# A change to a kernel

A Trainium2 kernel in raw Bass. Each change is traced through the code before it is run; then its result is given, and at the end why.

## The inputs

From the reference program:

~~~python
kernel_name = 'mk_gnn_preln_d2_gnn_r8_896af3'
_drawn_inputs = setup_inputs
def setup_inputs(seed: int=0):
    np.random.seed(seed)
    _w = jnp.asarray
    def _rec_inputs():
        import jax
        import jax.numpy as jnp
        _gk = jax.random.key(seed)
        x = -8.776e-05 + 1 * jax.random.normal(jax.random.fold_in(_gk, 1), (1250, 512), jnp.float32)
        _s = jax.random.randint(jax.random.fold_in(_gk, 2), (20000,), 0, 1250, jnp.int32)
        _d = jax.random.randint(jax.random.fold_in(_gk, 3), (20000,), 0, 1250, jnp.int32)
        _loop = jnp.arange(1250, dtype=jnp.int32)
        src = jnp.concatenate([_s, _d, _loop])
        dst = jnp.concatenate([_d, _s, _loop])
        _o = jnp.argsort(dst, stable=True)
        src = src[_o]
        dst = dst[_o]
        edge_weight = jax.random.uniform(jax.random.fold_in(_gk, 13), (41250,), jnp.float32, 0.0, 0.999998)
        return (x, src, dst, edge_weight)
    x, src, dst, edge_weight = _rec_inputs()
    def _L0_gnn_setup():
        import jax, jax.numpy as jnp
        import numpy as np
        N_NODES = 1250
        N_EDGES = 20000
        D_FEAT = 512
        OUT_CH = 512
        key = jax.random.key(seed)
        k1, k2, k3, k4 = jax.random.split(key, 4)
        x = jax.random.normal(k1, (N_NODES, D_FEAT), dtype=jnp.float32)
        edge_index = jax.random.randint(k2, (N_EDGES, 2), 0, N_NODES, dtype=jnp.int64)
        W = jax.random.normal(k3, (OUT_CH, 2 * D_FEAT), dtype=jnp.float32) / np.sqrt(2 * D_FEAT)
        b = jax.random.normal(k4, (OUT_CH,), dtype=jnp.float32) * 0.01
        return {'x': x, 'edge_index': edge_index, 'num_local_nodes': N_NODES, 'W': W, 'b': b}
    _L0_gnn_all = _L0_gnn_setup()
    _L0_gnn_in = {k: v for k, v in _L0_gnn_all.items() if k in ('W', 'b')}
    del _L0_gnn_all
    def _L1_gnn_setup():
        import jax, jax.numpy as jnp
        import numpy as np
        N_NODES = 12500
        N_EDGES = 50000
        IN_FT = 512
        OUT_FT = 512
        key = jax.random.key(seed)
        k_feat, k_ei, k_ew, k_w, k_a = jax.random.split(key, 5)
        feat = jax.random.normal(k_feat, (N_NODES, IN_FT), dtype=jnp.float32)
        edge_index = jax.random.randint(k_ei, (2, N_EDGES), 0, N_NODES, dtype=jnp.int64)
        edge_weight = jax.random.uniform(k_ew, (N_EDGES,), dtype=jnp.float32)
        bound = float(np.sqrt(6.0 / (IN_FT + OUT_FT)))
        W = jax.random.uniform(k_w, (OUT_FT, IN_FT), dtype=jnp.float32, minval=-bound, maxval=bound)
        alpha = jnp.array(0.25, dtype=jnp.float32)
        return {'feat': feat, 'edge_index': edge_index, 'edge_weight': edge_weight, 'num_nodes': N_NODES, 'W': W, 'alpha': alpha}
    _L1_gnn_all = _L1_gnn_setup()
    _L1_gnn_in = {k: v for k, v in _L1_gnn_all.items() if k in ('W', 'alpha')}
    del _L1_gnn_all
    return {'x': x, 'src': src, 'dst': dst, 'edge_weight': edge_weight, 'L0_gnn_W': _L0_gnn_in['W'], 'L0_gnn_b': _L0_gnn_in['b'], 'L1_gnn_W': _L1_gnn_in['W'], 'L1_gnn_alpha': _L1_gnn_in['alpha']}
def setup_inputs(seed=0):
    import zlib
    import numpy as np
    out = dict(_drawn_inputs(seed))
    spreads = {}
    factors = {'L0_gnn_b': 3.811}
    for name, (base, spread) in spreads.items():
        noise = np.random.default_rng([zlib.crc32(name.encode()), seed]).standard_normal(out[name].shape)
        drawn = base * np.exp(spread * noise) if base else spread * noise
        out[name] = jnp.asarray(drawn.astype(out[name].dtype))
    for name, factor in factors.items():
        out[name] = (out[name] * factor).astype(out[name].dtype)
    return out
~~~

## The kernel

This version passes the check below. Parts that the changes do not touch are left out, as marked.

~~~python
from contextlib import ExitStack
import concourse.bass as bass
from concourse import mybir
ALU = mybir.AluOpType
ACT = mybir.ActivationFunctionType
AX = mybir.AxisListType
F32 = mybir.dt.float32
F32R = mybir.dt.float32r
BF16 = mybir.dt.bfloat16
F16 = mybir.dt.float16
I32 = mybir.dt.int32
U16 = mybir.dt.uint16
# ... lines 13 to 17 left out
NBLK = N // BN
NBKT = NBLK * NBLK
EROWS = 125
ECOLS = E // EROWS
# ... lines 22 to 25 left out
NBP = NBLK // 2
NMIX = NBLK * NBP
MGRP = -(-NMIX // GRP)
# ... lines 29 to 42 left out
CHUNK = 66
NCHUNK = ECOLS // CHUNK
PICK = 7
NPICK = -(-NBKT // PICK)
HCOLS = 11
KINDS = ["AADADADADAVDADAADADADAADADADVADAD" * 2] * (NCHUNK - 1) + ["DAADVADADAV" * 6]
PE_COLS = [(k, c) for k in range(NCHUNK) for c in range(CHUNK) if KINDS[k][c] != "D"]
DMA_COLS = [(k, c) for k in range(NCHUNK) for c in range(CHUNK) if KINDS[k][c] == "D"]
FIRST = [sum(at < k for at, _ in PE_COLS) for k in range(NCHUNK + 1)]
ACT_BEFORE = [sum(KINDS[k][c] == "A" for k, c in PE_COLS[:q]) for q in range(len(PE_COLS))]
DVE_BEFORE = [sum(KINDS[k][c] == "V" for k, c in PE_COLS[:q]) for q in range(len(PE_COLS))]
BATCH = 14
BATCHES_OF = [range(k * BATCH, len(DMA_COLS), 2 * BATCH) for k in range(2)]
SENT = [sum(min(BATCH, len(DMA_COLS) - n) for n in BATCHES_OF[k]) for k in range(2)]
# ... lines 57 to 63 stand in the diff
UNROLL = 4
TURNS = (NGRP - 4) // UNROLL
REST = 2 + TURNS * UNROLL
KC = D // P
# ... lines 68 to 71 left out
IN_RANGE = "the offsets come from counts of started blocks and buckets, 1 to 10 or 100 by construction"
assert EROWS * ECOLS == E and NCHUNK * CHUNK == ECOLS and ECOLS % HCOLS == 0 and CHUNK % 2 == 0
assert 2 * NCHUNK == NBLK and UNROLL % 2 == 0 and GRP % 2 == 0 and NT * TILE <= 2 * MID_SLOT < UPPER
def build(nc, x, src, dst, edge_weight, w0, b0, w1, alpha, out):
    rows_dram = nc.dram_tensor("edge_rows", [2, AGRP, GRP * P], BF16).ap()
    table_dram = nc.dram_tensor("edge_table", [1 + P * NT, TABLE_FIELDS], F32).ap()
    with ExitStack() as top:
        def sb(name, shape, dt, scope=top, side="left"):
            return scope.enter_context(nc.sbuf_tensor(name, shape, dt, side=side))
        def sem(name):
            return top.enter_context(nc.semaphore(name))
        S = sb("S", [P, NBLK, D], F32)
        ident = sb("ident", [P, P], F32)
# ... lines 85 to 105 left out
        with ExitStack() as early:
            w_in = sb("w_in", [P, KC, 2 * D], F32, early, "right")
            zeros = sb("zeros", [P, NT, TABLE_FIELDS], F32, early, "right")
            def early_sb(name, shape, dt):
                return sb(name, shape, dt, early, "right")
            ones = early_sb("ones", [P, P], F32)
            before = early_sb("before", [P, P], F32)
            same_col = early_sb("same_col", [HCOLS * NBLK, HCOLS], F32)
            same_blk = early_sb("same_blk", [HCOLS * NBLK, NBLK], F32)
            masked = early_sb("masked", [HCOLS * NBLK, NBLK, HCOLS], F32)
            by_col = early_sb("by_col", [HCOLS * NBLK, NBLK], F32)
            spread_sum = early_sb("spread_sum", [HCOLS * NBLK, NBLK, NBLK], F32)
            zt = early_sb("zt", [EROWS, NBKT], F32)
            tiles_of = early_sb("tiles_of", [EROWS, NBKT], F32)
            tiles_to = early_sb("tiles_to", [EROWS, NBKT], F32)
# ... lines 121 to 132 stand in the diff
        scope_ab = ExitStack()
        a_hi = sb("a_hi", [BN, NBLK * D], F32R, scope_ab, "right")
        a_lo = sb("a_lo", [BN, NBLK * D], F32R, scope_ab, "right")
        b_hi = sb("b_hi", [BN, NBLK * D], F32R, scope_ab, "right")
        b_lo = sb("b_lo", [BN, NBLK * D], F32R, scope_ab, "right")
        with ExitStack() as scope:
            def sb1(name, shape, dt, where=scope):
                return sb(name, shape, dt, where)
# ... lines 141 to 153 left out
            with ExitStack() as ranks:
                hot = sb1("hot", [EROWS + 3, NBKT, CHUNK], BF16, ranks)
            with ExitStack() as back:
# ... lines 157 to 159 left out
                started = sb1("started", [NBKT, PURE], F32, back)
                odd = sb1("odd", [P, MIXC], F32, back)
                spare_d = sb1("spare_d", [P, NT], F32, back)
            hot_room = sb1("hot_room", [P, NBKT * CHUNK], BF16)
            weight_all = raw[:, :, W_AT]
            iota = sb1("iota", [P, NT + 1], F32)
# ... lines 166 to 176 stand in the diff
            row_no = sb1("row_no", [EROWS, ECOLS], I32)
            mix_no = sb1("mix_no", [EROWS, ECOLS], F32)
            in_mix = sb1("in_mix", [EROWS, CHUNK], BF16)
            bkt_small = sb1("bkt_small", [NBKT, 8], F32)
            w0T = [sb1(f"w0T_{part}", [P, 2 * KC, D], F32R) for part in ("hi", "lo")]
# ... lines 182 to 184 left out
            h1T = [sb1(f"h1T_{part}", [P, KC, BN + 1], F32R) for part in ("hi", "lo")]
# ... lines 186 to 190 left out
            total_ps = psum[0:EROWS, 1, 0:NBKT]
            base_col_ps = psum[0:NBKT, 1, 128:129]
            HALF = CHUNK // 2
            def count_ps(k):
                return [psum[0:NBLK, bank, 0:HALF * NBLK] for bank in ((0, 2) if k == 1 else (4, 5))]
# ... lines 196 to 200 left out
            x_in = [sem(f"x_in{part}") for part in range(2)]
            w_loaded = sem("w_loaded")
            small_in = sem("small_in")
            consts = sem("consts")
# ... lines 205 to 221 left out
            started_ready = sem("started_ready")
            tables_ps = sem("tables_ps")
            counted = sem("counted")
# ... lines 225 to 231 stand in the diff
            slot_bases = sem("slot_bases")
            rows_in = sem("rows_in")
            hot_made = sem("hot_made")
            prefixed = sem("prefixed")
            planes_clear = sem("planes_clear")
            picked = sem("picked")
# ... lines 238 to 263 left out
            with nc.Block() as block:
                @block.sync
                def _(sp):
                    for rows in SPLIT:
                        sp.dma_start(src_i[rows], src.rearrange("(p c) -> p c", p=EROWS)[rows]).then_inc(src_in, 16)
                    for part, blocks in enumerate(X_PARTS):
                        for rows in SPLIT:
                            sp.dma_start(S[rows, blocks], x.rearrange("(b p) d -> p b d", p=BN)[rows, blocks]).then_inc(x_in[part], 16)
                        if part == 0:
                            sp.dma_start(w_in[:], w0.rearrange("(o p) i -> p o i", p=P)).then_inc(w_loaded, 16)
                    sp.dma_start(bias_row[:], b0.rearrange("(a d) -> a d", a=1)).then_inc(small_in, 16)
                    sp.dma_start(alpha_t[:], alpha.rearrange("(a d) -> a d", a=1).to_broadcast([P, 1])).then_inc(small_in, 16)
# ... lines 276 to 290 stand in the diff
                    sp.dma_start(raw.rearrange("p t f -> p (t f)"),
                                 table_dram[1:1 + P * NT].rearrange("(p t) f -> p (t f)", p=P)).then_inc(table_in, 16)
                    sp.wait_ge(table_in, 16)
                    sp.wait_ge(small_in, 32)
                @block.gpsimd
                def _(pool):
                    steps = [0]
                    def own(ins):
                        steps[0] += 1
                        ins.then_inc(pool_own, 1)
                        pool.wait_ge(pool_own, steps[0])
                    pool.iota(iota[:], [[1, NT + 1]], base=0, channel_multiplier=0,
                              allow_small_or_imprecise_dtypes=True).then_inc(consts, 1)
                    own(pool.memset(ones[:], 1.0))
                    pool.affine_select(out=ident[:], in_=ones[:], compare_op=ALU.is_equal, fill=0.0, base=0,
                                       pattern=[[-1, P]], channel_multiplier=1).then_inc(consts, 1)
                    own(pool.affine_select(out=before[:], in_=ones[:], compare_op=ALU.is_gt, fill=0.0, base=0,
                                           pattern=[[1, P]], channel_multiplier=-1))
# ... lines 309 to 316 stand in the diff
                              allow_small_or_imprecise_dtypes=True).then_inc(consts, 1)
                    pool.tensor_copy(ones_r[:], ones[0:2, :]).then_inc(ones_row_r, 1)
                    own(pool.memset(all_one, 1.0))
                    own(pool.tensor_scalar(t1, n_bkt, -(NBLK - 1) / 2, 1.0 / NBLK, ALU.add, ALU.mult))
                    own(pool.tensor_scalar(t2, t1, MAGIC, None, ALU.add))
                    own(pool.tensor_scalar(t3, t2, -MAGIC, -float(NBLK), ALU.add, ALU.mult))
                    own(pool.tensor_tensor(t1, n_bkt, t3, ALU.add))
                    own(pool.tensor_scalar(t2, t1, -1.0, 1.0, ALU.mult, ALU.add))
                    own(pool.tensor_scalar(src_start, t2, 0.0, None, ALU.max))
                    pool.tensor_scalar(dst_coef, src_start, -float(NBLK), 1.0, ALU.mult, ALU.add).then_inc(table_coef, 1)
# ... lines 327 to 330 left out
                    pool.tensor_tensor(fields[:, :, CODE_AT + 2], weight[:], fields[:, :, CODE_AT + 1],
                                       ALU.subtract).then_inc(fields_ready, 1)
                    pool.wait_ge(small_in, 32)
                    own(pool.tensor_copy(bias_part[0][:], bias_row[:]))
                    own(pool.tensor_tensor(bias_part[1][:], bias_row[:], bias_part[0][:].bitcast(F32), ALU.subtract))
# ... lines 336 to 339 left out
                    for n, (k, at) in enumerate(DMA_COLS):
                        c = k * CHUNK + at
# ... lines 342 to 351 left out
                    pool.tensor_tensor(weight_l[:], weight_all, weight_h[:].bitcast(F32), ALU.subtract)
                @block.vector
                def _(dve):
                    steps = [0]
                    def own(ins):
                        steps[0] += 1
                        ins.then_inc(vstep, 1)
                        dve.wait_ge(vstep, steps[0])
                    def hot_of_block(k, s):
                        cols = slice(k * CHUNK, (k + 1) * CHUNK)
                        dve.tensor_tensor(hot[0:EROWS, s * NBLK:(s + 1) * NBLK, :], dig_d[:, :, cols],
# ... lines 363 to 391 stand in the diff
                        cols = slice(k * CHUNK, (k + 1) * CHUNK)
# ... lines 393 to 399 stand in the diff
                        own(dve.tensor_scalar(quotient, slot[:], -(TILE - 1) / 2, 1.0 / TILE, ALU.add, ALU.mult))
                        own(dve.tensor_scalar(whole, quotient, MAGIC, -MAGIC, ALU.add, ALU.add))
                        own(dve.tensor_tensor(after, whole, upper, ALU.subtract))
                        dve.scalar_tensor_tensor(out=at, in0=whole, scalar=-float(TILE), in1=slot[:], op0=ALU.mult, op1=ALU.add)
                        dve.tensor_scalar(in_mix[:], after, float(MID_TILE), None, ALU.is_equal)
                        own(dve.scalar_tensor_tensor(out=tile, in0=after, scalar=float(MID_TILE), in1=whole, op0=ALU.is_le, op1=ALU.add))
                        own(dve.copy_predicated(tile, in_mix[:].bitcast(U16), mix_no[:, cols]))
                        dve.scalar_tensor_tensor(out=row_no[:, cols], in0=at, scalar=float(NT), in1=tile, op0=ALU.mult,
                                                 op1=ALU.add).then_inc(slots_ready, 1)
                    def column(q):
                        k, at = PE_COLS[q]
                        r = q % RING
                        c = k * CHUNK + at
# ... lines 413 to 418 left out
                        else:
                            shape = [EROWS, PIECES, TILE]
                            dve.scalar_tensor_tensor(out=lane_piece[r][:], in0=iota[0:EROWS, 0:TILE].unsqueeze(1).to_broadcast(shape),
                                                     scalar=lane[:, k % 2, at:at + 1],
                                                     in1=fields[:, c, PIECE_AT:PIECE_AT + PIECES].unsqueeze(2).to_broadcast(shape),
                                                     op0=ALU.is_equal, op1=ALU.mult).then_inc(dve_pieces, 1)
                    def low_of_h(b):
                        dve.wait_ge(hT_hi, b + 1)
                        dve.tensor_tensor(h1T[1][:, :, 0:BN], turn_ps, h1T[0][:, :, 0:BN].bitcast(F32),
                                          ALU.subtract).then_inc(hT_lo, 1)
# ... lines 429 to 434 left out
                    own(dve.tensor_scalar(blk_a[:], node_f[:], -(BN - 1) / 2, 1.0 / BN, ALU.add, ALU.mult))
# ... lines 436 to 440 left out
                    dve.wait_ge(consts, 2)
                    by = ident[0:HCOLS * NBLK, 0:HCOLS * NBLK].rearrange("p (s c) -> p s c", s=NBLK)
                    dve.tensor_reduce(same_col[:], by.rearrange("p s c -> p c s"), AX.X, ALU.add).then_inc(dconst, 1)
                    dve.tensor_reduce(same_blk[:], by, AX.X, ALU.add).then_inc(dconst, 1)
# ... lines 445 to 448 left out
                    own(dve.tensor_scalar(pair_of, blk[:, 1, :], -0.5, 0.5, ALU.add, ALU.mult))
                    own(dve.tensor_scalar(pair_of, pair_of, MAGIC, 1.0 - MAGIC, ALU.add, ALU.add))
                    dve.scalar_tensor_tensor(out=mix_no[:], in0=blk[:, 0, :], scalar=float(NBP), in1=pair_of, op0=ALU.mult, op1=ALU.add)
# ... lines 452 to 454 left out
                    own(dve.tensor_tensor(masked[:], hist_ps.rearrange("p (d c) -> p d c", d=NBLK),
                                          same_col[:].unsqueeze(1).to_broadcast(shape), ALU.mult))
                    own(dve.tensor_reduce(by_col[:], masked[:], AX.X, ALU.add))
                    shape = [HCOLS * NBLK, NBLK, NBLK]
                    dve.tensor_tensor(spread_sum[:], same_blk[:].unsqueeze(2).to_broadcast(shape),
                                      by_col[:].unsqueeze(1).to_broadcast(shape), ALU.mult).then_inc(spread_done, 1)
                    hot_of_block(0, 5)
                    dve.tensor_copy(iota_h[:], iota[:, 0:P])
                    dve.memset(planes[:], 0.0).then_inc(planes_clear, 1)
                    dve.wait_ge(totals, 1)
                    by_pair = [t.rearrange("p (q k) -> p q k", k=2) for t in (total_ps, zt, tiles_of, tile_base, slot_base)]
                    total_p, zt_p, tiles_p, base_p, slot_p = by_pair
                    dve.tensor_scalar(zt_p[:, :, 0], total_p[:, :, 0], -(TILE - 1) / 2, 1.0 / TILE, ALU.add, ALU.mult)
                    own(dve.tensor_reduce(both[:], total_p, AX.X, ALU.add))
                    own(dve.tensor_scalar(zt_p[:, :, 1], both[:], (TILE - 1) / 2 - TILE, 1.0 / TILE, ALU.add, ALU.mult))
                    own(dve.tensor_scalar(tiles_of[:], zt[:], MAGIC, -MAGIC, ALU.add, ALU.add))
                    own(dve.tensor_tensor(zt_p[:, :, 1], tiles_p[:, :, 1], tiles_p[:, :, 0], ALU.subtract))
                    own(dve.tensor_scalar(tiles_p[:, :, 1], zt_p[:, :, 1], 0.0, None, ALU.max))
                    in_blk, pair_a, pair_b, pair_to, start = (blk_small[:, k, :] for k in range(5))
                    own(dve.tensor_reduce(in_blk, tiles_of.rearrange("p (s d) -> p s d", s=NBLK), AX.X, ALU.add))
                    own(dve.tensor_scalar(pair_a, in_blk, (PAIR - 1) / 2, 1.0 / PAIR, ALU.add, ALU.mult))
                    own(dve.tensor_scalar(pair_a, pair_a, MAGIC, -MAGIC, ALU.add, ALU.add))
                    own(dve.tensor_tensor_scan(pair_to, ones_row[:, 0:NBLK], pair_a, float(MIXC // PAIR), ALU.mult, ALU.add))
                    own(dve.tensor_tensor(pair_b, pair_to, pair_a, ALU.subtract))
                    own(dve.tensor_tensor_scan(tiles_to[:], ones_row[:], tiles_of[:], 0.0, ALU.mult, ALU.add))
                    own(dve.tensor_tensor(zt[:], tiles_to[:], tiles_of[:], ALU.subtract))
                    first_of_blk = zt.rearrange("p (s d) -> p s d", s=NBLK)[:, :, 0]
                    own(dve.scalar_tensor_tensor(out=start, in0=pair_b, scalar=float(PAIR), in1=first_of_blk,
                                                 op0=ALU.mult, op1=ALU.subtract))
                    by_blk = tile_base.rearrange("p (s d) -> p s d", s=NBLK)
                    dve.tensor_tensor(by_blk, zt.rearrange("p (s d) -> p s d", s=NBLK),
                                      start.unsqueeze(2).to_broadcast([EROWS, NBLK, NBLK]), ALU.add).then_inc(base_ready, 1)
                    dve.wait_ge(base_ready, 1)
                    dve.tensor_scalar(slot_p[:, :, 0], base_p[:, :, 0], float(TILE), None, ALU.mult)
# ... lines 489 to 501 stand in the diff
                    upper_bits = local[:, 0, :]
                    own(dve.scalar_tensor_tensor(out=upper_bits, in0=node_f[:, 0, :], scalar=float(TILE), in1=node_f[:, 1, :],
                                                 op0=ALU.mult, op1=ALU.add))
                    own(dve.scalar_tensor_tensor(out=upper_bits, in0=blk[:, 0, :], scalar=-float(BN * TILE), in1=upper_bits,
                                                 op0=ALU.mult, op1=ALU.add))
                    own(dve.scalar_tensor_tensor(out=upper_bits, in0=blk[:, 1, :], scalar=-(UPPER / 2 + BN), in1=upper_bits,
                                                 op0=ALU.mult, op1=ALU.add))
                    own(dve.scalar_tensor_tensor(out=upper_bits, in0=pair_of, scalar=UPPER, in1=upper_bits,
                                                 op0=ALU.mult, op1=ALU.add))
                    dve.tensor_scalar(fields[:].bitcast(I32)[:, :, CODE_AT], upper_bits, float(SHIFT_S * TILE + 1) - UPPER,
                                      65536.0, ALU.add, ALU.mult).then_inc(code_ready, 1)
# ... lines 513 to 520 left out
                    for k in range(NCHUNK):
                        for i in range(FIRST[k + 1] - FIRST[k]):
                            q = FIRST[k] + i
                            column(q)
                            if k == 0 and i == 1:
# ... lines 526 to 528 left out
                                dve.tensor_tensor(shift[0:BN, :], neg_mean[0:BN, :], rstd[0:BN, :], ALU.mult).then_inc(rstd_ready, 1)
                            b, stage = divmod(q - REST_AT, STEP)
                            if stage == 0 and 0 <= b < NBLK:
                                low_of_h(b)
                            if k + 1 < NCHUNK:
# ... lines 534 to 544 stand in the diff
                                    dve.wait_ge(slots_ready, k + 2)
                            elif i == 0:
                                dve.wait_ge(base_out, 1)
                                dve.tensor_scalar(started[:], iota[0:NBKT, MIXC:NT], col_base, None, ALU.is_ge).then_inc(started_ready, 1)
# ... lines 549 to 552 left out
                    dve.tensor_scalar(odd[:], code[:, 0:MIXC], 0.0, -2.0, ALU.is_lt, ALU.mult)
# ... lines 554 to 559 left out
                    own(dve.scalar_tensor_tensor(out=local_d[:, 0:MIXC], in0=odd[:], scalar=1.0, in1=local_d[:, 0:MIXC],
                                                 op0=ALU.add, op1=ALU.mult))
                    dve.tensor_scalar(local_o[:], local_d[:, 0:MIXC], -1.0, None, ALU.mult)
                @block.tensor
                def _(pe):
                    def count(k, cols):
                        for c in cols:
                            if c == 0 and k > 1:
                                pe.wait_ge(picked, k * NPICK)
                            at = k * CHUNK + c
                            mm = pe.matmul(count_ps(k)[c // HALF][:, (c % HALF) * NBLK:(c % HALF + 1) * NBLK],
                                           dig_s[:, :, at], dig_d[:, :, at], start=True, stop=True)
                        if CHUNK - 1 in cols:
                            mm.then_inc(counted, 1)
                    def prefix(k, g):
                        n = k * NPICK + g
                        nb = min(PICK, NBKT - g * PICK)
                        if g == 0:
                            pe.wait_ge(hot_made, (k + 1) * NBLK)
                            pe.wait_ge(rows_in, 32 * (k + 1))
                            pe.wait_ge(upper_in, 16)
                        if n >= 3:
                            pe.wait_ge(picked, n - 2)
                        pe.matmul(psum[0:EROWS, 3 + n % 3, 0:nb * CHUNK], before_b[0:EROWS + 3, 0:EROWS],
                                  hot[:, g * PICK:g * PICK + nb, :].rearrange("p b c -> p (b c)"),
# ... lines 585 to 612 left out
                    def turn_h(b):
# ... lines 614 to 616 left out
                        for c in range(KC):
                            mm = pe.transpose(turn_ps[:, c, :], h1[:, c * P:(c + 1) * P], ident[0:BN, 0:BN])
# ... lines 619 to 641 left out
                    pe.wait_ge(digits_ready, 2 * NBLK)
                    pe.wait_ge(grouped, 1)
                    for g in range(ECOLS // HCOLS):
                        cols = slice(g * HCOLS, (g + 1) * HCOLS)
# ... lines 646 to 655 stand in the diff
                    weights(0)
                    pe.wait_ge(slot_bases, 1)
                    pe.matmul(base_col_ps, tile_base[0:1, :], ones[0:1, 0:1], start=True, stop=True).then_inc(base_col, 1)
                    weights(1)
# ... lines 660 to 664 left out
                    pe.wait_ge(count_out, 2)
                    for k in range(NCHUNK):
                        last = FIRST[k + 1] - FIRST[k] - 1
                        for i in range(last + 1):
# ... lines 669 to 679 left out
                            part = i - last + COUNT_BACK
                            if k + 2 < NCHUNK and 0 <= part < 3:
                                count(k + 2, range(CHUNK // 3 * part, CHUNK // 3 * (part + 1)))
                            if k + 1 < NCHUNK:
                                if PREFIX_AT <= i < PREFIX_AT + NPICK:
                                    prefix(k + 1, i - PREFIX_AT)
                            elif i == 6:
# ... lines 687 to 690 left out
                                pe.matmul(psum[0:1, 5, 0:PURE // PAIR], src_start, started[:, 0:PURE:PAIR],
                                          start=True, stop=True).then_inc(tables_ps, 1)
                @block.scalar
                def _(act):
# ... lines 695 to 708 stand in the diff
                        if KINDS[k][at] != "A":
                            return
                        r = q % RING
                        c = k * CHUNK + at
                        act.wait_ge(col_hot, ACT_BEFORE[q] + 1)
                        for f in range(PIECES):
                            ins = act.activation(lane_piece[r][:, f, :], hot_lane[r][:], ACT.Copy,
                                                 scale=fields[:, c, PIECE_AT + f:PIECE_AT + f + 1])
                        ins.then_inc(act_pieces, 1)
# ... lines 718 to 720 left out
                    def out_of_psum(b, m, part, done):
                        act.copy((a_hi, b_hi, a_lo, b_lo)[2 * part + m][:, b * D:(b + 1) * D],
# ... lines 723 to 726 left out
                    act.wait_ge(consts, 3)
                    act.copy(ident_b[:], ident[:])
                    act.copy(before_b[:], before[:]).then_inc(act_own, 1)
                    act.mul(minus_ident[:], ident[:], -1.0).then_inc(act_own, 1)
                    for v in range(NBLK):
                        act.wait_ge(digits_ready, v + 1)
                        ins = act.copy(by_group[:, :, v, :], dig_s[:, v, :].rearrange("p (g c) -> p g c", c=HCOLS))
                    ins.then_inc(grouped, 1)
                    steps = [2]
                    def step(ins):
                        steps[0] += 1
                        ins.then_inc(act_own, 1)
                        act.wait_ge(act_own, steps[0])
                    def moments(blocks):
                        for b in blocks:
                            step(act.activation(h1[:], S[0:BN, b, :], ACT.Identity, accum_out=sums[:, 0, b:b + 1]))
                        these = slice(blocks[0], blocks[-1] + 1)
                        step(act.mul(neg_mean[0:BN, these], sums[:, 0, these], -1.0 / D))
                        for b in blocks:
                            step(act.activation(h1[:], S[0:BN, b, :], ACT.Square, bias=neg_mean[0:BN, b:b + 1],
                                                accum_out=sums[:, 1, b:b + 1]))
                    def turned_weights(pair):
                        for i in (2 * pair, 2 * pair + 1):
                            act.wait_ge(w_ps, i + 1)
                            act.copy(w0T[0][:, i, :], psum[:, 6 + i % 2, :]).then_inc(w_hi, 1)
                        for i in (2 * pair, 2 * pair + 1):
                            act.wait_ge(w_low, i + 1)
                            act.copy(w0T[1][:, i, :], psum[:, 6 + i % 2, :]).then_inc(w_lo, 1)
                    act.wait_ge(act_own, 2)
                    act.wait_ge(x_in[0], 32)
# ... lines 757 to 765 stand in the diff
                    act.wait_ge(x_in[1], 32)
                    moments(range(2, NBLK))
                    act.wait_ge(dconst, 1)
# ... lines 769 to 773 left out
                    for k in range(NCHUNK):
                        for i in range(FIRST[k + 1] - FIRST[k]):
                            q = FIRST[k] + i
                            pieces(q)
                            if k + 2 < NCHUNK and i == FIRST[k + 1] - FIRST[k] - 1 - COPY_BACK:
                                copy_counts(k + 2)
                            for b in range(NBLK):
# ... lines 781 to 785 left out
                                if stage == ROUND_AT:
                                    act.wait_ge(h_ps, b + 1)
                                    act.copy(h1T[0][:, :, 0:BN], turn_ps).then_inc(hT_hi, 1)
# ... lines 789 to 795 left out
                            if k == NCHUNK - 1 and i == 9:
                                act.wait_ge(tables_ps, 1)
                                act.activation(expand_at[:, :, 0:GRP], psum[0:1, 3, 0:PURE].rearrange("p (g j) -> p g j", j=GRP),
                                               ACT.Copy, bias=float((NBLK - 1) * D), scale=float(D))
                                act.activation(gather_at[:, :, 0:GRP], psum[0:1, 4, 0:PURE].rearrange("p (g j) -> p g j", j=GRP),
                                               ACT.Copy, bias=-float(BN), scale=float(BN))
                                for table in (expand_at, gather_at):
                                    act.activation(table[:, :, GRP:GRP + 2],
                                                   psum[0:1, 5, 0:PURE // PAIR].rearrange("p (g h) -> p g h", h=2),
                                                   ACT.Copy, bias=-float(D), scale=float(D))
        scope_m, scope = ExitStack(), ExitStack()
        M = sb("M", [BN, NBKT, BN], F32, scope_m)
# ... lines 808 to 893 left out
        with nc.Block() as block:
            @block.sync
            def _(sp):
                for f, row in enumerate((row_d, row_s)):
                    sp.wait_ge(rows_out, f + 1)
                    sp.dma_start(rows_dram[f], row[:]).then_inc(rows_stored[f], 16)
                for g in range(1, AGRP):
                    for f in range(2):
                        k = (g - 1) % SPREADS * 2 + f
                        if g == 1:
                            sp.wait_ge(rows_stored[f], 16)
                        if g == 2 and f == 0:
                            sp.wait_ge(first_spread, 2)
                        if g > SPREADS:
                            had = g - SPREADS
                            sp.wait_ge(squared, squares_before(had) + (f + 1 if had < NGRP else 3 - f))
                        at = row_of(g)
                        sp.dma_start(spread[k][:], rows_dram[f, at:at + 1, :].to_broadcast([BN, GRP * P])).then_inc(spread_in[k], 16)
                sp.wait_ge(edge_ready, PURE + NMIX)
                sp.dma_start(w1_in[:], w1.rearrange("(o p) i -> p o i", p=P)).then_inc(w1_loaded, 16)
                for b in range(NBLK):
                    sp.wait_ge(out_ready, b + 1)
                    for rows in SPLIT:
                        sp.dma_start(out[b * BN:(b + 1) * BN, :][rows], result[b % 2][rows]).then_inc(stored[b % 2], 16)
                for k in range(2):
                    sp.wait_ge(stored[k], 32 * (NBLK // 2))
            @block.gpsimd
            def _(pool):
# ... lines 922 to 927 left out
                def weigh(g, k, h, first=False):
# ... lines 929 to 932 left out
                    for f, part in enumerate((weight_h[:].bitcast(F32), weight_l)):
                        pool.tensor_tensor(hot_w[h][:, :, f, :], hot_d[k][:, 0, h * PAIR:(h + 1) * PAIR, :],
                                           part[:, bass.ds(g * GRP + (MIXC + h * PAIR), PAIR)].unsqueeze(2)
                                           .to_broadcast([P, PAIR, OHW]), ALU.mult).then_inc(hots_w, 1)
                def add_weights(g, h, first=False):
                    at = offsets(g, h)
                    pool.wait_ge(m_joined, g * 2 + h + 1)
                    for j in range(PAIR):
# ... lines 941 to 944 left out
                        part = M.rearrange("p b n -> p (b n)")[:, bass.ds(at[j], BN)]
                        pool.tensor_tensor(part, part, pair_w[h][:, j, 0, 0:BN], ALU.add).then_inc(m_added, 1)
# ... lines 947 to 959 left out
                def weigh_mixed(m):
# ... lines 961 to 968 left out
                    for f, part in enumerate((weight_h[:].bitcast(F32), weight_l)):
                        pool.tensor_tensor(hot_w[h][:, f], hot_d[(NGRP + u) % 2][:, :, j, :],
                                           part[:, m:m + 1].unsqueeze(2).to_broadcast([P, 2, OHW]), ALU.mult).then_inc(mix_weighed, 1)
# ... lines 972 to 977 left out
            def _(pe):
# ... lines 979 to 1068 left out
                def sum_mixed(m):
# ... lines 1070 to 1074 left out
                    pe.matmul(node_ps[s % 2][:], hot_s[k][:, j, 0:BN], msg_lo[j][:], start=False,
                              stop=p == NBP - 1).then_inc(tile_summed, 1)
# ... lines 1077 to 1125 left out
                for b in range(NBLK):
# ... lines 1127 to 1129 left out
                    if b < 2:
                        pe.wait_ge(mix_added, NMIX - 1 + b)
# ... lines 1132 to 1150 left out
            def _(act):
# ... lines 1152 to 1157 left out
                def one_hot_of(n, hot):
                    act.wait_ge(squared, n)
                    act.activation(hot[:], square[:], ACT.Relu, bias=1.0, scale=-1.0).then_inc(turned, 1)
                def copy_weights(g, h, first=False):
# ... lines 1162 to 1164 left out
                    act.copy(pair_w[h][:], m_ps[h][:]).then_inc(m_copied, 1)
# ... lines 1166 to 1209 left out
                for f, row in enumerate((row_d, row_s)):
                    act.wait_ge(rows_ps, f + 1)
                    act.copy(row[:], edge_ps[f][0:AGRP, :]).then_inc(rows_out, 1)
# ... lines 1213 to 1231 left out
                def high_of_m(d):
                    act.copy(M_d[d % 2][0][:, :, 0:BN], blocks_of_m(d)).then_inc(m_hi, 1)
# ... lines 1234 to 1237 left out
                def high_of_w1(i):
                    act.wait_ge(w1_ps, i + 1)
                    act.copy(w1T[0][:, i, :], psum[:, i, :]).then_inc(w1_hi, 1)
# ... lines 1241 to 1253 left out
                for b in range(NBLK):
# ... lines 1255 to 1263 left out
                    if b >= 1:
                        act.wait_ge(g_ps, b)
                        act.copy(G[0][:, b - 1, :], psum[0:BN, 6 + (b - 1) % 2, :]).then_inc(g_hi, 1)
                act.wait_ge(mix_added, NMIX)
                high_of_m(0)
                act.wait_ge(g_ps, NBLK)
                act.copy(G[0][:, NBLK - 1, :], psum[0:BN, 6 + (NBLK - 1) % 2, :]).then_inc(g_hi, 1)
# ... lines 1271 to 1275 left out
            def _(dve):
# ... lines 1277 to 1297 left out
                def group(g, k, start=None, last=False):
                    for j in range(GRP):
                        dve.wait_ge(hi_ready, g * GRP + j + 1)
                        dve.scalar_tensor_tensor(out=msg_lo[j][:], in0=edge_ps[j][:], scalar=0.0,
                                                 in1=msg_hi[j][:].bitcast(F32), op0=ALU.max,
                                                 op1=ALU.subtract).then_inc(lo_ready, 1)
# ... lines 1304 to 1337 left out
                def rest(b):
# ... lines 1339 to 1342 left out
                    dve.scalar_tensor_tensor(out=shift[0:BN, lo:hi], in0=mv[:, lo:hi, 0], scalar=-1.0,
                                             in1=rstd[0:BN, lo:hi], op0=ALU.mult, op1=ALU.mult).then_inc(rstd3, 1)
                def low_of(out, value, high, done):
                    dve.tensor_tensor(out, value, high.bitcast(F32), ALU.subtract).then_inc(done, 1)
# ... lines 1347 to 1366 left out
                def add_block(s):
                    dve.wait_ge(tile_summed, PURE + (s + 1) * NBP)
# ... lines 1369 to 1373 left out
                def mixed(u):
                    for m in tiles_of_mix(u):
                        j = m % GRP
                        dve.wait_ge(hi_ready, PURE + m + 1)
                        dve.scalar_tensor_tensor(out=msg_lo[j][:], in0=edge_ps[j][:], scalar=0.0,
                                                 in1=msg_hi[j][:].bitcast(F32), op0=ALU.max,
                                                 op1=ALU.subtract).then_inc(lo_ready, 1)
# ... lines 1381 to 1442 left out
                for b in range(NBLK):
# ... lines 1444 to 1452 left out
                    dve.tensor_scalar(neg_part[:], o, 0.0, alpha_t[0:BN, :], ALU.min, ALU.mult).then_inc(out_step, 1)
# ... lines 1454 to 1476 left out
~~~

## The check

Each version is built for the chip and then run in the instruction-level simulator with its race detector on. The run must end, and the outputs must be finite and agree with the reference within bounds. A version can fail by a data race, a semaphore race, a deadlock, NaN or inf, wrong values, a read of memory that it has not written, or a refusal by the build. The simulator fills memory that was never written with NaN and refuses most reads of bytes that still belong to an earlier tile.

## Change 1, to the kernel above

~~~diff
--- before.py
+++ after.py
@@ -57,7 +57,7 @@
 SPLIT = (slice(0, 112), slice(112, BN))
 X_PARTS = (slice(0, 2), slice(2, NBLK))
 BASES_AT, PREFIX_AT, PICK_AT, SLOTS_AT = 4, 9, 14, 30
-COUNT_BACK, COPY_BACK = 7, 1
+COUNT_BACK, COPY_BACK = 7, 3
 STEP = 16
 NORMAL_AT, TURN_AT, ROUND_AT, REST_AT, PRODUCT_AT = 2, 5, 8, 12, 13
 HI_AT, LOW_AT, LO_AT = (19, 23), (23, 26), (27, 29)
@@ -121,12 +121,11 @@
             tile_base = early_sb("tile_base", [EROWS, NBKT], F32)
             slot_base = early_sb("slot_base", [EROWS, NBKT], F32)
             both = early_sb("both", [EROWS, NMIX], F32)
-            own_mix = early_sb("own_mix", [NBLK, NBLK, NBP], F32)
-            mix_at = early_sb("mix_at", [NBLK, NBP], F32)
-            base_up = early_sb("base_up", [NBLK, NBLK, CHUNK], BF16)
+            own_mix = early_sb("own_mix", [NBKT, NBP * NBLK, 2], F32)
+            base_up = early_sb("base_up", [NBKT, CHUNK], BF16)
             blk_small = early_sb("blk_small", [EROWS, 6, NBLK], F32)
             ones_row = early_sb("ones_row", [EROWS, NBKT], F32)
-            own_base = early_sb("own_base", [NBLK, NBLK, NBLK], F32)
+            own_base = early_sb("own_base", [NBKT, NBKT], F32)
             bias_row = early_sb("bias_row", [1, D], F32)
             bias_part = [sb(f"bias_{part}", [1, D], F32R, early, "right") for part in ("hi", "lo")]
             by_group = early_sb("by_group", [EROWS, ECOLS // HCOLS, NBLK, HCOLS], BF16)
@@ -166,11 +165,14 @@
             minus_ident = sb1("minus_ident", [P, P], F32R)
             ones_r = sb1("ones_r", [2, P], F32R)
             before_b = sb1("before_b", [P, P], BF16)
-            keep = sb1("keep", [NBLK, NBLK, CHUNK + 1], BF16)
-            counts = sb1("counts", [NBLK, NBLK, CHUNK + 1], F32)
-            base_hi = sb1("base_hi", [NBLK, NBLK, CHUNK], BF16)
-            base_lo = sb1("base_lo", [NBLK, NBLK, CHUNK], BF16)
-            planes = sb1("planes", [EROWS, PICK, CHUNK], F32)
+            keep = sb1("keep", [NBKT, CHUNK + 1], BF16)
+            counts_out = sb1("counts_out", [NBLK, NBLK, CHUNK], BF16)
+            counts = sb1("counts", [NBKT, CHUNK + 2], BF16)
+            running = [sb1(f"running{k}", [NBKT, CHUNK + 1], F32) for k in range(2)]
+            base_hi = sb1("base_hi", [NBKT, CHUNK], BF16)
+            base_lo = sb1("base_lo", [NBKT, CHUNK], BF16)
+            bases_at = sb1("bases_at", [NBKT, 2], F32)
+            planes = sb1("planes", [EROWS, 2 * PICK, CHUNK], F32)
             slot = sb1("slot", [EROWS, CHUNK], F32)
             tile_no = sb1("tile_no", [EROWS, 2, CHUNK], F32)
             lane = sb1("lane", [EROWS, 2, CHUNK], F32)
@@ -225,7 +227,7 @@
             count_out = sem("count_out")
             scan_step = sem("scan_step")
             base_rows = sem("base_rows")
-            carried = sem("carried")
+            counts_in = sem("counts_in")
             upper_row = sem("upper_row")
             mix_bases = sem("mix_bases")
             upper_in = sem("upper_in")
@@ -276,15 +278,21 @@
                     sp.wait_ge(cleared, 1)
                     sp.dma_start(table_dram[1:1 + P * NT].rearrange("(p t) f -> p (t f)", p=P),
                                  zeros.rearrange("p t f -> p (t f)")).then_inc(cleared_dram, 16)
+                    def counts_by_bucket(k):
+                        sp.wait_ge(count_out, k + 1)
+                        if k > 0:
+                            sp.wait_ge(scan_step, k)
+                        sp.dma_start(counts[:, 2:CHUNK + 2], counts_out[:]).then_inc(counts_in, 16)
+                    counts_by_bucket(0)
                     for k in range(NCHUNK):
                         for r, part in enumerate((base_hi, base_lo)):
                             sp.wait_ge(base_rows, 2 * k + r + 1)
-                            sp.dma_start(hot[EROWS + r:EROWS + r + 1].rearrange("p (s d) c -> p s (d c)", s=NBLK),
-                                         part.rearrange("s d c -> s (d c)")).then_inc(rows_in, 16)
+                            sp.dma_start(hot[EROWS + r:EROWS + r + 1], part[:]).then_inc(rows_in, 16)
                         if k == 0:
                             sp.wait_ge(upper_row, 1)
-                            sp.dma_start(hot[EROWS + 2:EROWS + 3].rearrange("p (s d) c -> p s (d c)", s=NBLK),
-                                         base_up.rearrange("s d c -> s (d c)")).then_inc(upper_in, 16)
+                            sp.dma_start(hot[EROWS + 2:EROWS + 3], base_up[:]).then_inc(upper_in, 16)
+                        if k + 1 < NCHUNK:
+                            counts_by_bucket(k + 1)
                     for k in range(2):
                         sp.wait_ge(scattered[k], 16 * SENT[k])
                     sp.wait_ge(slots_ready, NCHUNK)
@@ -309,8 +317,8 @@
                     pool.affine_select(out=before[:], in_=before[:], compare_op=ALU.is_gt, fill=1.0, base=EROWS,
                                        pattern=[[0, P]], channel_multiplier=-1).then_inc(consts, 1)
                     pool.memset(zeros[:], 0.0).then_inc(cleared, 1)
-                    own(pool.memset(keep[:], 1.0))
-                    pool.memset(keep[:, :, 0], 0.0).then_inc(consts, 1)
+                    pool.memset(counts[:, 0:2], 0.0)
+                    pool.memset(keep[:], 1.0).then_inc(consts, 1)
                     own(pool.iota(n_bkt, [[0, 1]], base=0, channel_multiplier=1,
                                   allow_small_or_imprecise_dtypes=True))
                     pool.iota(minus_no[:], [[0, 1]], base=-1, channel_multiplier=-1,
@@ -363,29 +371,30 @@
                                           dig_s[:, s, cols].unsqueeze(1).to_broadcast([EROWS, NBLK, CHUNK]),
                                           ALU.mult).then_inc(hot_made, 1)
                     def bases(k):
-                        dve.wait_ge(count_out, k + 1)
+                        dve.wait_ge(counts_in, 16 * (k + 1))
+                        start = bases_at[:, 0:1] if k == 0 else running[(k - 1) % 2][:, CHUNK:CHUNK + 1]
                         if k > 0:
-                            dve.wait_ge(carried, k)
-                        dve.tensor_tensor_scan(counts.rearrange("s d c -> s (d c)"), keep.rearrange("s d c -> s (d c)"),
-                                               counts.rearrange("s d c -> s (d c)"), 0.0, ALU.mult,
+                            dve.wait_ge(scan_step, k)
+                        dve.tensor_tensor_scan(running[k % 2][:], keep[:], counts[:, 1:CHUNK + 2], start, ALU.mult,
                                                ALU.add).then_inc(scan_step, 1)
                         if k > 0:
                             dve.wait_ge(rows_in, 32 * k)
                         dve.wait_ge(scan_step, k + 1)
-                        dve.tensor_copy(base_hi[:], counts[:, :, 0:CHUNK]).then_inc(base_rows, 1)
+                        dve.tensor_copy(base_hi[:], running[k % 2][:, 0:CHUNK]).then_inc(base_rows, 1)
                         dve.wait_ge(base_rows, 2 * k + 1)
-                        dve.tensor_tensor(base_lo[:], counts[:, :, 0:CHUNK], base_hi[:], ALU.subtract).then_inc(base_rows, 1)
-                        dve.wait_ge(base_rows, 2 * k + 2)
-                        dve.tensor_copy(counts[:, :, 0], counts[:, :, CHUNK]).then_inc(carried, 1)
+                        dve.tensor_tensor(base_lo[:], running[k % 2][:, 0:CHUNK], base_hi[:], ALU.subtract).then_inc(base_rows, 1)
                     def pick(k, g):
                         n = k * NPICK + g
                         nb = min(PICK, NBKT - g * PICK)
                         dve.wait_ge(prefixed, n + 1)
-                        if g > 0:
+                        half = PICK * (g % 2) if k == 0 else 0
+                        if g == 0:
+                            dve.wait_ge(planes_clear, k + 1)
+                        elif k == 0:
+                            dve.wait_ge(picked, n - 1)
+                        else:
                             dve.wait_ge(picked, n)
-                        else:
-                            dve.wait_ge(planes_clear, k + 1)
-                        dve.copy_predicated(planes[:, 0:nb, :].rearrange("p b c -> p (b c)"),
+                        dve.copy_predicated(planes[:, half:half + nb, :].rearrange("p b c -> p (b c)"),
                                             hot[0:EROWS, g * PICK:g * PICK + nb, :].rearrange("p b c -> p (b c)").bitcast(U16),
                                             psum[0:EROWS, 3 + n % 3, 0:nb * CHUNK]).then_inc(picked, 1)
                     def slots(k):
@@ -393,7 +402,8 @@
                         quotient, upper, whole, after = (planes[:, i, :] for i in range(4))
                         tile, at = tile_no[:, k % 2, :], lane[:, k % 2, :]
                         dve.wait_ge(picked, (k + 1) * NPICK)
-                        own(dve.tensor_reduce(slot[:], planes.rearrange("p b c -> p c b"), AX.X, ALU.add))
+                        used = planes[:, 0:2 * PICK if k == 0 else PICK, :]
+                        own(dve.tensor_reduce(slot[:], used.rearrange("p b c -> p c b"), AX.X, ALU.add))
                         own(dve.tensor_scalar(quotient, slot[:], -MID_SLOT, 1.0 / UPPER, ALU.add, ALU.mult))
                         own(dve.tensor_scalar(upper, quotient, MAGIC, -MAGIC, ALU.add, ALU.add))
                         own(dve.scalar_tensor_tensor(out=slot[:], in0=upper, scalar=-UPPER, in1=slot[:], op0=ALU.mult, op1=ALU.add))
@@ -489,13 +499,13 @@
                     dve.scalar_tensor_tensor(out=slot_p[:, :, 1], in0=base_p[:, :, 0], scalar=float(TILE),
                                              in1=total_p[:, :, 0], op0=ALU.mult, op1=ALU.add).then_inc(slot_bases, 1)
                     dve.wait_ge(slot_bases, 1)
-                    own(dve.tensor_tensor(own_base[:], slot_base.rearrange("p (s d) -> p s d", s=NBLK)[0:NBLK],
-                                          ident[0:NBLK, 0:NBLK].unsqueeze(2).to_broadcast([NBLK, NBLK, NBLK]), ALU.mult))
-                    own(dve.tensor_reduce(counts[:, :, 0], own_base.rearrange("p s d -> p d s"), AX.X, ALU.add))
-                    own(dve.tensor_tensor(own_mix[:], base_p.rearrange("p (s q) k -> p s q k", s=NBLK)[0:NBLK, :, :, 1],
-                                          ident[0:NBLK, 0:NBLK].unsqueeze(2).to_broadcast([NBLK, NBLK, NBP]), ALU.mult))
-                    dve.tensor_reduce(mix_at[:], own_mix.rearrange("p s q -> p q s"), AX.X, ALU.add).then_inc(mix_bases, 1)
+                    dve.scalar_tensor_tensor(out=own_base[:], in0=slot_base[0:NBKT, :], scalar=1.0, in1=ident[0:NBKT, 0:NBKT],
+                                             op0=ALU.mult, op1=ALU.mult, accum_out=bases_at[:, 0:1]).then_inc(mix_bases, 1)
+                    dve.scalar_tensor_tensor(out=own_mix[:], in0=base_p[0:NBKT, :, 1:2].to_broadcast([NBKT, NMIX, 2]), scalar=1.0,
+                                             in1=ident[0:NBKT, 0:NBKT].rearrange("p (q k) -> p q k", k=2),
+                                             op0=ALU.mult, op1=ALU.mult, accum_out=bases_at[:, 1:2]).then_inc(mix_bases, 1)
                     dve.wait_ge(consts, 5)
+                    dve.wait_ge(mix_bases, 1)
                     bases(0)
                     for s in range(6, NBLK):
                         hot_of_block(0, s)
@@ -534,11 +544,11 @@
                                 if i < NBLK:
                                     hot_of_block(k + 1, i)
                                 if i == NBLK:
-                                    dve.memset(planes[:], 0.0).then_inc(planes_clear, 1)
+                                    dve.memset(planes[:, 0:PICK, :], 0.0).then_inc(planes_clear, 1)
                                 if i == BASES_AT:
                                     bases(k + 1)
                                 for g in range(NPICK):
-                                    if i == PICK_AT + g // 2 * 2:
+                                    if i == PICK_AT + g:
                                         pick(k + 1, g)
                                 if i == SLOTS_AT:
                                     slots(k + 1)
@@ -646,10 +656,10 @@
                         mm = pe.matmul(hist_ps, by_group[:, g].rearrange("p s c -> p (s c)"), dig_d[:, :, cols],
                                        start=(g == 0), stop=(g == ECOLS // HCOLS - 1))
                     mm.then_inc(hist_done, 1)
+                    count(0, range(CHUNK))
                     pe.wait_ge(spread_done, 1)
                     pe.matmul(total_ps, ones[0:HCOLS * NBLK, 0:EROWS], spread_sum.rearrange("p s d -> p (s d)"),
                               start=True, stop=True).then_inc(totals, 1)
-                    count(0, range(CHUNK))
                     count(1, range(CHUNK))
                     pe.wait_ge(w_loaded, 16)
                     pe.wait_ge(act_own, 2)
@@ -695,14 +705,14 @@
                     def copy_counts(k):
                         act.wait_ge(counted, k + 1)
                         if k > 0:
-                            act.wait_ge(carried, k)
+                            act.wait_ge(counts_in, 16 * k)
                         if k == 1:
                             for h in range(2):
-                                ins = act.copy(counts[:, :, 1 + h * HALF:1 + (h + 1) * HALF],
+                                ins = act.copy(counts_out[:, :, h * HALF:(h + 1) * HALF],
                                                count_ps(k)[h].rearrange("s (c d) -> s d c", d=NBLK))
                             ins.then_inc(count_out, 1)
                             return
-                        act.copy(counts[:, :, 1:CHUNK + 1].rearrange("s d (h c) -> s d h c", h=2),
+                        act.copy(counts_out.rearrange("s d (h c) -> s d h c", h=2),
                                  psum[0:NBLK, 4:6, 0:HALF * NBLK].rearrange("s h (c d) -> s d h c", d=NBLK)).then_inc(count_out, 1)
                     def pieces(q):
                         k, at = PE_COLS[q]
@@ -757,9 +767,8 @@
                     moments(range(2))
                     copy_counts(0)
                     turned_weights(0)
-                    act.wait_ge(mix_bases, 1)
-                    act.activation(base_up.rearrange("s (q k) c -> s q (k c)", k=2),
-                                   mix_at[:].unsqueeze(2).to_broadcast([NBLK, NBP, 2 * CHUNK]), ACT.Copy,
+                    act.wait_ge(mix_bases, 2)
+                    act.activation(base_up[:], bases_at[:, 1:2].to_broadcast([NBKT, CHUNK]), ACT.Copy,
                                    bias=-float(MID_TILE) * UPPER, scale=UPPER).then_inc(upper_row, 1)
                     turned_weights(1)
                     copy_counts(1)
~~~

### Trace

1. Hunks in order.
 - `COPY_BACK` goes from 1 to 3.
 - `own_mix`, `base_up` and `own_base` become bucket-per-partition (100 rows), and `mix_at` goes.
 - `keep` and `counts` become [100, 67] and [100, 68] BF16. `counts_out`, `running` x2 and `bases_at` are new, and `planes` doubles to 14 rows.
 - Semaphore `carried` becomes `counts_in`.
 - SP gains `counts_by_bucket`, and the row DMAs change shape.
 - Pool clears `counts[:, 0:2]` and fills `keep` with 1.
 - `bases`, `pick` and `slots` are rewritten. The base extraction uses `accum_out`. The later memset covers 7 planes, and picks run one per column.
 - PE runs `count(0)` before `spread_done`.
 - ACT copies to `counts_out`, waits `counts_in`, and fills `base_up` from `bases_at`.

2. Space. The left side, per partition, before: keep 1340, counts 2680, two bases 2640, planes 1848, total 8508 bytes. After: 134 + 1320 + 136 + 536 + 264 + 8 + 3696 = 6094. The early side trades 1320 for 132 in `base_up` and adds 200 in `own_mix`. Both shrink. Later early buffers move by about 1 KiB relative to `a_hi` and its fellows, which reuse that space. The lines ordering those writes are mostly left out, so nothing is concluded from them.

3. Scan values. In0 is `keep`, 67 ones; in1 is `counts[:, 1:68]`, whose first element is column 1. Who writes column 1? `pool.memset(counts[:, 0:2], 0.0)`. Output element 0 is therefore start + 0, element j is start plus the counts of columns 0 to j-1, and element 66 is the next chunk's start. `running[(k - 1) % 2][:, CHUNK:CHUNK + 1]` reads exactly element 66. Counts per column and bucket cannot exceed 125 edges, so BF16 holds them exactly, and the state is written as F32.

4. Is the column 0:2 memset ordered before the scan? It has no increment of its own, but the `keep` memset behind it increments `consts`. Increments are iota 1, ident 2, before 3, keep 4, minus_no 5, and DVE waits 5. The Trainium skill gives Pool queues as strict FIFO, each core taking its next instruction after its share of the last; the instruction completes only when all eight cores are done. Completion of the `keep` memset thus covers the earlier one. The old zeroing of `keep` needed `own` because it overwrote the same bytes; here the two memsets are disjoint.

5. Handshake on `counts_out` and `counts`.
 - k=0: ACT waits counted 1, copies, and count_out becomes 1. SP sends, and counts_in becomes 16. DVE waits 16, scans, and scan_step becomes 1.
 - k=1: ACT waits counted 2 and counts_in 16 before overwriting `counts_out`. SP waits count_out 2 and scan_step 1 before overwriting `counts`. DVE waits 32.
 - Only one DMA on `counts_in` is in flight at a time, since DMA k+1 needs scan k, which needs the full count of DMA k. A partial-count mix-up is excluded by `sp.wait_ge(scan_step, k)`.
 - Last trip, k=4 (2·NCHUNK = 10): `if k + 1 < NCHUNK` stops a sixth transfer.

6. Could SP block the circle? In iteration 0 SP waits `upper_row`, which ACT gives after `copy_counts(0)`, `turned_weights(0)` and `mix_bases` 2. DVE issues both mix_bases instructions before it blocks in `bases(0)`. `bases(0)` needs only count_out 1 and SP's first transfer, which stands before the loop. ACT then goes on to `copy_counts(1)`, for which counts_in is already 16. No cycle.

7. `running` and row reuse. Scan k overwrites the buffer read by base_lo(k-2). `bases(k-1)` waited rows_in 32(k-1), which requires base_rows 2(k-1), so that read is over. `base_hi` is rewritten after rows_in 32k, base_lo likewise, and the removed carry copy has no other printed reader. Rows 125 and 126 of `hot` are replaced while prefix might read them? `bases(k+1)` follows `slots(k)`, which waits picked (k+1)·15, so every prefix of k has finished.

8. Base extraction. `slot_base` rows are alike because `ones` sums into all 125 rows. Multiplying rows 0:100 by `ident` and summing gives partition r its own base. For `own_mix`, element (q, k) holds the pair base, and the identity picks q = r // 2, matching the old (s, q) spread. DVE waits mix_bases 1 before using column 0 as the scan's start, and ACT waits 2 before column 1. Both increments come in order from DVE. The pointer scalar is F32 and [100, 1].

9. DMA shapes. `counts[:, 2:68]` is [100, 66] from [10, 10, 66]; both hold 6600 elements, with bucket s·10 + d in the same flat order. Partition steps appear in dim 0 only on either side. The printed older DMA paired [1, 10, 660] with [10, 660], so equal rank is not demanded there; whether a three-to-two regrouping is accepted is not shown. `hot[125:126]` [1, 100, 66] from [100, 66] is of the older kind. No cast occurs, so HWDGE serves.

10. Picks. k=0: g=1 writes half 7 and waits picked 0; g=2 writes half 0 and waits picked 1, so pick 0 is over; g=14 has nb=2, half 0, and waits 13, so pick 12 is over. The initial memset clears all 14 planes. `slots(0)` sums 14. For k≥1, half 0 is used with wait n, and 7 planes are cleared and summed. Scratch planes 0 to 3 are free by then.

11. Schedule of picks against prefixes. Each earlier chunk has 38 PE columns (14 D per 33). Picks fall at i = 14 to 28, slots at 30. Prefix g sits at 9+g and needs pick g-3, at 11+g. The old formula gave 11+g for even g-3 and 10+g otherwise, so DVE need lead PE by no more than before.

12. `COPY_BACK` 3. count(k+2) runs at i = 30, 31, 32 on PE, and ACT copies at 34. ACT has already issued pieces through 34, so PE can reach 32. `counts_in` 16(k+2) follows from bases(k+1) at column 4.

13. `count(0)` moved up. It writes banks 4 and 5, while DVE may be reading `hist_ps`, no longer held back by `spread_done`. Does `hist_ps` sit there? Its definition is left out. The printed neighbours, `total_ps` in bank 1 and count(1) in banks 0 and 2, do not place it. A bank conflict can be neither shown nor excluded. Its readers are ordered by counted, and prefix 1 and 2 at k=0 still wait rows_in 32, which implies the copy of count 0.

14. Weighing. No certain fault was found. The riskiest new access is the shared `counts` buffer between DMA and scan, closed by `sp.wait_ge(scan_step, k)` and `dve.wait_ge(counts_in, 16 * (k + 1))`. What stays open is the bank of `hist_ps` and the regrouped DMA shape. The forecast is a pass, with a bank race as the main alternative.

Verdict before the run: it passes the check (chance of passing: 77 in 100).

### Result

The version passed the check. It also gave the right result on a Trainium2 chip.

## Why change 1 passed

A near version failed with a data race:

~~~text
RaceCondition: Single-core race (core 0)
WRITE(counts) without proper synchronization with prior op WRITE(counts) which is Pool instruction #12, but this WRITE is only synchronized with Pool instructions through #11. The current op is SDMA packets on HWDGE queue of SP (qSPDynamicHW) engines 0,1,2,3,4,5,6,7,8,9 (#10 on engine 0).
The two writes touch different bytes of one aligned 4-byte SBUF block, which the hardware read-modify-writes as a unit.
Prior Instruction I-117 :  PL Memset out=[dt.bfloat16@counts_set:[[67, 100], [1, 1]]] mode=Const constant=0 
[cut]
~~~

From that version to this one:

~~~diff
--- before.py
+++ after.py
@@ -168,5 +168,5 @@
             keep = sb1("keep", [NBKT, CHUNK + 1], BF16)
             counts_out = sb1("counts_out", [NBLK, NBLK, CHUNK], BF16)
-            counts = sb1("counts", [NBKT, CHUNK + 1], BF16)
+            counts = sb1("counts", [NBKT, CHUNK + 2], BF16)
             running = [sb1(f"running{k}", [NBKT, CHUNK + 1], F32) for k in range(2)]
             base_hi = sb1("base_hi", [NBKT, CHUNK], BF16)
@@ -283,5 +283,5 @@
                         if k > 0:
                             sp.wait_ge(scan_step, k)
-                        sp.dma_start(counts[:, 1:CHUNK + 1], counts_out[:]).then_inc(counts_in, 16)
+                        sp.dma_start(counts[:, 2:CHUNK + 2], counts_out[:]).then_inc(counts_in, 16)
                     counts_by_bucket(0)
                     for k in range(NCHUNK):
@@ -318,5 +318,5 @@
                                        pattern=[[0, P]], channel_multiplier=-1).then_inc(consts, 1)
                     pool.memset(zeros[:], 0.0).then_inc(cleared, 1)
-                    pool.memset(counts[:, 0:1], 0.0)
+                    pool.memset(counts[:, 0:2], 0.0)
                     pool.memset(keep[:], 1.0).then_inc(consts, 1)
                     own(pool.iota(n_bkt, [[0, 1]], base=0, channel_multiplier=1,
@@ -376,5 +376,5 @@
                         if k > 0:
                             dve.wait_ge(scan_step, k)
-                        dve.tensor_tensor_scan(running[k % 2][:], keep[:], counts[:], start, ALU.mult,
+                        dve.tensor_tensor_scan(running[k % 2][:], keep[:], counts[:, 1:CHUNK + 2], start, ALU.mult,
                                                ALU.add).then_inc(scan_step, 1)
                         if k > 0:
~~~

The easiest place to break is the pad column of `counts`. Pool clears it with `pool.memset(counts[:, 0:2], 0.0)`, and SP fills the rest with a DMA. Before the first transfer the printed SP waits are only `sp.wait_ge(cleared, 1)`, which covers the `zeros` memset just before it, and `count_out`. None covers the `counts` memset, which likely is why the message reads "only synchronized with Pool instructions through #11" for a write that clashes with #12.

The memset and that first transfer are thus unordered in this version too; later transfers wait `scan_step`, which comes after `dve.wait_ge(consts, 5)`. `sp.dma_start(counts[:, 2:CHUNK + 2], counts_out[:])` keeps it right: BF16 column 2 starts at byte 4, so the memset owns bytes 0 to 3 and the DMA bytes 4 to 135. In the near version the memset wrote bytes 0 to 1 and the DMA began at byte 2, inside one 4-byte word. The scan now reads `counts[:, 1:CHUNK + 2]`, still 67 elements led by a zero.

The deciding rule, that an aligned 4-byte SBUF block is read-modify-written as a unit, comes from the message. The Trainium skill's DMA page says only that SDMA read-modify-writes below 512 B and gives no granule. The scan's read of the pad is ordered by `dve.wait_ge(consts, 5)`.

The trace in hindsight. The forecast was right, but the deciding question was missed. Step 4 ordered the memset of `counts` against the scan only; no step set it against the DMA into the neighbouring columns.

Step 6, "counts_in is already 16": not shown. ACT has passed `mix_bases` 2, which does not imply the transfer landed; it only will, without a cycle.

Step 12, "`counts_in` 16(k+2) follows from bases(k+1)", holds: transfer k+1 supplies that value after scan k, `bases(k+1)` waits for it at column 4, and the later columns that ACT needs from DVE come after that wait.

The space sum 6094, 38 columns, 15 picks and the banks recount correctly. Step 9's regrouped DMA builds. Step 13 rested on the left-out `hist_ps`; no bank conflict was reported, and the chip's result was right.

To carry over. When a memset on one engine and an unordered DMA write neighbouring 2-byte elements of one SBUF row, check the byte where they meet: the race detector treats an aligned 4-byte block as one unit, so disjoint elements can still race.
